# A change to a kernel

A Trainium2 kernel in raw Bass. Each change is traced through the code before it is run; then its result is given, and at the end why.

## The inputs

From the reference program:

~~~python
kernel_name = 'mk_metaformer_d4_conv_nhwc256_r4_f9f41d'
~~~

The reference program's inputs, by name, type and shape:

~~~text
x: float32 [2, 16, 16, 64]
L0_conv_in_proj_w: float32 [64, 256]
L0_conv_conv_w: float32 [128, 128, 3, 3]
L0_conv_conv_b: float32 [128]
L0_conv_xproj_w: float32 [192, 128]
L0_conv_dt_w: float32 [4, 128, 16]
L0_conv_dt_b: float32 [4, 128]
L0_conv_A_logs: float32 [4, 128, 16]
L0_conv_Ds: float32 [4, 128]
L0_conv_out_proj_w: float32 [128, 64]
L0_ffn_Wr: float32 [64, 8]
L0_ffn_br: float32 [8]
L0_ffn_ln_g: float32 [8, 64]
L0_ffn_ln_b: float32 [8, 64]
L0_ffn_W1: float32 [8, 64, 256]
L0_ffn_b1: float32 [8, 256]
L0_ffn_W2: float32 [8, 256, 64]
L0_ffn_b2: float32 [8, 64]
L1_conv_qkv_w: float32 [192, 64]
L1_conv_qkv_b: float32 [192]
L1_conv_proj_w: float32 [64, 64]
L1_conv_proj_b: float32 [64]
L1_conv_rpb: float32 [8, 13, 13]
L1_ffn_Wg: float32 [64, 8]
L1_ffn_bg: float32 [8]
L1_ffn_W1: float32 [8, 64, 256]
L1_ffn_b1: float32 [8, 256]
L1_ffn_W2: float32 [8, 256, 64]
L1_ffn_b2: float32 [8, 64]
L2_conv_W1: float32 [64, 16]
L2_conv_b1: float32 [16]
L2_conv_W2: float32 [16, 36]
L2_conv_b2: float32 [36]
L2_ffn_gate_w: float32 [64, 8]
L2_ffn_gate_b: float32 [8]
L2_ffn_w1: float32 [8, 64, 256]
L2_ffn_b1: float32 [8, 256]
L2_ffn_w2: float32 [8, 256, 64]
L2_ffn_b2: float32 [8, 64]
L3_conv_W: float32 [64, 64]
L3_ffn_gate_w: float32 [64, 16]
L3_ffn_gate_b: float32 [16]
L3_ffn_w1: float32 [16, 64, 128]
L3_ffn_w2: float32 [16, 64, 128]
L3_ffn_w3: float32 [16, 128, 64]
~~~

## The kernel

This version passes the check below. Parts that the changes do not touch are left out, as marked.

~~~python
from contextlib import ExitStack
import concourse.bass as bass
from concourse import mybir
import numpy as np
ALU = mybir.AluOpType
ACT = mybir.ActivationFunctionType
F32 = mybir.dt.float32
BF16 = mybir.dt.bfloat16
X_AXIS = mybir.AxisListType.X
P = 128
BATCH, SIDE, CH = 2, 16, 64
TOKENS = BATCH * SIDE * SIDE
TB = TOKENS // P
HALVES = P // CH
BANK = 512
IMAGES, HALF, TPI = BATCH, TOKENS // BATCH, TOKENS // BATCH // P
BIG = 1.0e30
FLT_MAX = 3.4028234663852886e38
INNER, STATE, RANK, DIRS = 128, 16, 16, 4
TILE_CH = P // STATE
GROUPS = 4
PER_GROUP = 32 // TILE_CH
SEQ = SIDE * SIDE
PAIRS_PER_DIR = GROUPS * PER_GROUP // 2
PAIRS = DIRS * PAIRS_PER_DIR
HC_SLOTS = 4
PAD = SIDE + 2
HEADS, HEAD_CH, WIN = 8, 8, 7
KEY_ROWS = 11
KEYS = KEY_ROWS * SIDE
KEY_HALF = KEYS // 2
# ... lines 32 to 38 left out
E_OF = [8, 8, 8, 16]
LN_OF_FFN = [1, 3, 5, 7]
EPS = [1e-6, 1e-5, 1e-6, 1e-5, 1e-6, 1e-5, 1e-6, 1e-5]
NORMS = [(n, im) for n in range(1, 6) for im in range(IMAGES)] + [(6, 0), (7, 0), (6, 1), (7, 1)]
RING = 8
# ... lines 44 to 54 stand in the diff
    ctx = ExitStack()
    with ctx:
        def sb(name, shape, dt=F32):
            return ctx.enter_context(nc.sbuf_tensor(name, shape, dt))
        def sem(name):
            return ctx.enter_context(nc.semaphore(name))
        ps = ctx.enter_context(nc.psum_tensor("ps", [P, 8, BANK], F32))
        def bank(i):
            return ps[:, i, :]
        def decay_banks(i):
            return ps[:, 2 * (i % 2):2 * (i % 2) + 2, :]
        def input_bank(i):
            return 6 if i == 1 else 4
# ... lines 68 to 78 stand in the diff
            return v[:, HALF * im:HALF * im + HALF]
        def of_image(im):
            return range(TPI * im, TPI * im + TPI)
# ... lines 82 to 93 left out
        state_sum = k32("state_sum").rearrange("p (m c) -> p m c", c=32)
# ... lines 95 to 99 left out
        def col(name, i=0):
            o = COLS_AT[name][0] + i
            return cols[:, o:o + 1]
        def colv(name):
            o, n = COLS_AT[name]
            return cols[:, o:o + n]
# ... lines 106 to 110 left out
        xt = sb("xt", [P, TOKENS])
        stats = sb("stats", [P, TB, 6])
        mv = sb("mv", [P, TB, 2])
        ve = sb("ve", [P, 2, TB])
        rstd = sb("rstd", [P, 2, TB])
        sq = sb("sq", [P, TB])
# ... lines 117 to 120 left out
        aneg = sb("aneg", [P, 64])
        w_out = sb("w_out", [P, CH])
        idle = sb("idle", [P, 512], BF16)
        wr = [sb(f"wr_{f}", [P, E_OF[f]]) for f in range(4)]
        b1f = sb("b1f", [P, 16])
# ... lines 126 to 131 left out
        w_pt = sb("w_pt", [P, CH])
        arena = sb("arena", [P, ARENA])
# ... lines 134 to 140 stand in the diff
        xp = view(18944 + 2048, 2 * PAD * PAD).rearrange("p (b h w) -> p b h w", b=2, h=PAD)
        states = [view(o, 1024).rearrange("p (s l) -> p s l", s=2) for o in (25088, 26112, 31232, 32256, 15616, 16640)]
        copied = [view(o, 1024).rearrange("p (s l) -> p s l", s=2) for o in (7168, 8192)]
        w_in = view(27136, 2 * INNER)
        w_conv = view(27392, TAPS * INNER).rearrange("p (s c) -> p s c", s=TAPS)
        w_xdt = view(28544, DIRS * P)[0:RANK].rearrange("p (k c) -> p k c", k=DIRS)
        w_dt = view(29056, DIRS * P)[0:RANK].rearrange("p (k c) -> p k c", k=DIRS)
        w_fdt = view(29568, DIRS * P).rearrange("p (k c) -> p k c", k=DIRS)
# ... lines 149 to 155 stand in the diff
        four = [view(6144 + 512 * q, 512) for q in range(4)]
        gate = view(9728, 1024).rearrange("p (r l) -> p r l", r=2)
        w1 = [sb("w1_0", [P, 8 * P])[:], view(11264, 1024), view(12288, 1024), view(13312, 2048)]
        w2 = [sb("w2_0", [P, 16, CH])[:]] + [view(19456 + 1024 * f, 1024).rearrange("p (b c) -> p b c", c=CH) for f in range(3)]
        qf = view(0, 1024).rearrange("p (a l) -> p a l", a=2)
        kf = view(1024, 1024).rearrange("p (a l) -> p a l", a=2)
# ... lines 162 to 171 stand in the diff
        ex = sb("ex", [P, 64]); ww = sb("ww", [P, 64]); wr1 = sb("wr1", [P, 64]); wr2 = sb("wr2", [P, 64])
# ... lines 173 to 180 left out
        spread_var, unscale_ready, half_ready = sem("spread_var"), sem("unscale_ready"), sem("half_ready")
        var_ready, rstd_ready, ln_ready = sem("var_ready"), sem("rstd_ready"), sem("ln_ready")
        xt_padded, w_i2_padded = sem("xt_padded"), sem("w_i2_padded")
        xt_ps, resid = [sem("xt_ps_0"), sem("xt_ps_1")], sem("resid")
        xt_sb = [sem("xt_sb_act"), sem("xt_sb_dve")]
        zeroed = sem("zeroed")
# ... lines 187 to 193 stand in the diff
        b1f_ready, hc_last = sem("b1f_ready"), sem("hc_last")
        bc_ps, bc_sb, diag_ready = sem("bc_ps"), sem("bc_sb"), sem("diag_ready")
        first_cols_zero, bias_half = sem("first_cols_zero"), sem("bias_half")
        dspread, uspread, exp_done = sem("dspread"), sem("uspread"), sem("exp_done")
        mul_done, scan_done, hc_done, sum_done = sem("mul_done"), sem("scan_done"), sem("hc_done"), sem("sum_done")
        gated_ready, proj_ps = sem("gated_ready"), sem("proj_ps")
# ... lines 200 to 203 left out
        logits_read = sem("logits_read")
        oh_ready, count_ps = sem("oh_ready"), sem("count_ps")
        pool_mul, copied_ps, copied_sb = sem("pool_mul"), sem("copied_ps"), sem("copied_sb")
# ... lines 207 to 219 left out
        def probs_copy(eng, u):
# ... lines 221 to 223 left out
            src, dst = bank(5 + u % 2)[0:KEY_HALF], pt[:, u % 4]
            if u % 2 == 0:
                eng.activation(dst, src, ACT.Copy).then_inc(pt_sb[0], 1)
# ... lines 227 to 232 stand in the diff
            return v.rearrange("p (h w) -> p h w", h=SIDE)
        def grid(v):
            return v.rearrange("p (b h w) -> p b h w", b=2, h=SIDE)
        def delta_u(eng, k):
            if k == 2:
                eng.wait_ge(u_ready, 1)
            elif k:
# ... lines 240 to 246 stand in the diff
                sp.dma_start(dst, src).then_inc(load[name], 16)
# ... lines 248 to 284 left out
        def _(pool):
            def norm_scale(n, im):
                tt = slice(TPI * im, TPI * im + TPI)
                pool.wait_ge(var_ready, norm_no(n, im) + 1)
                pool.tensor_tensor(rstd[:, 0, tt], ve[:, 0, tt], mhalf[:, 0, tt], ALU.pow).then_inc(rstd_ready, 1)
            def unscaled(im):
                tt = slice(TPI * im, TPI * im + TPI)
                pool.wait_ge(spread_var, im + 1)
                pool.tensor_tensor(unscale[:, tt], ve[:, 1, tt], mhalf[:, 1, tt], ALU.pow).then_inc(unscale_ready, 1)
            pool.memset(mhalf[:, 0], -0.5).then_inc(pool_step, 1)
            pool.memset(idle[:], 0.0).then_inc(pool_step, 1)
            pool.memset(xt[:], 0.0).then_inc(xt_padded, 1)
            pool.memset(xp, 0.0).then_inc(zeroed, 1)
            pool.memset(mhalf[:, 1], 0.5).then_inc(half_ready, 1)
            pool.wait_ge(pool_step, 1)
# ... lines 300 to 313 stand in the diff
                if i == 0:
                    pool.wait_ge(bc_sb, 2)
                elif i % PAIRS_PER_DIR == 0:
                    pool.wait_ge(bc_sb, 2 * k + 2)
# ... lines 318 to 340 stand in the diff
                pool.wait_ge(inverse, v + 1)
                w = pr[:, 4 * (v % 4):4 * (v % 4) + 4]
                pool.tensor_tensor(w, w, spread_last(rrec[:, 4 * v:4 * v + 4], KEYS), ALU.mult).then_inc(normed, 1)
# ... lines 344 to 355 left out
        def _(act):
            act.wait_ge(xt_padded, 1)
            def turned(n):
                m = P if n % 2 else CH
                act.wait_ge(xt_ps[0], n + 1)
                act.activation(xt[0:m, 0:HALF], turn_bank(n, 0)[0:m, 0:HALF], ACT.Copy).then_inc(xt_sb[0], 1)
# ... lines 362 to 364 left out
            act.activation(aexp[:], bank(4)[:, 0:64], ACT.Exp).then_inc(aexp_ready, 1)
# ... lines 366 to 371 stand in the diff
            act.preload_act_table_set("softplus")
            for k in range(DIRS):
                act.wait_ge(dts_ps, k + 1)
                act.activation(dd[:, k, 0], bank(k), ACT.Softplus, bias=col("dt_b", k)).then_inc(delta_ready, 1)
# ... lines 376 to 379 left out
            def input_copy(turn):
                n, s = divmod(turn, 2)
                act.wait_ge(copied_ps, turn + 1)
                if n >= 2:
                    act.wait_ge(pool_mul, n - 1)
                act.activation(copied[n % 2][:, s], bank(7), ACT.Copy).then_inc(copied_sb, 1)
            def decays(i):
# ... lines 387 to 392 stand in the diff
                    a = decay_banks(i)[:, s].rearrange("p (b l) -> p b l", b=2)[:, :, 1:SEQ]
                    act.activation(a, a, ACT.Exp, scale=aneg[:, q:q + 1]).then_inc(exp_done, 1)
            decays(0)
            bc_copy(1)
            for i in range(1, PAIRS):
# ... lines 398 to 402 left out
                if i == 2:
                    act.wait_ge(u_back_ready, 1)
                    act.activation(grid(u[:, 3]), columns_first(u[:, 1]), ACT.Copy).then_inc(u_back_ready, 1)
                if k < DIRS - 1 and ii in (4, 6):
# ... lines 407 to 412 stand in the diff
                for j in range(16):
# ... lines 414 to 428 left out
            def second_gate(f, im):
                act.wait_ge(gap, IMAGES * f + im + 1)
                if f != 2:
                    tt = slice(TPI * im, TPI * im + TPI)
                    act.activation(th[:, tt], m2[:, tt], ACT.Tanh, scale=-0.5).then_inc(gap_act, 1)
# ... lines 434 to 449 stand in the diff
            act.preload_act_table(ACT.Exp)
# ... lines 451 to 512 left out
        def _(pe):
            def keep_warm(n, into=5):
                for _ in range(n):
                    pe.matmul(bank(into), idle[:, 0:P], idle[:], start=True, stop=True)
            def turn(n, im):
                m = P if n % 2 else CH
                for t in of_image(im):
                    pe.wait_ge(ln_ready, t + 1 if n == 0 else TPI * norm_no(n, im) + TPI + t % TPI + 1)
                    last = pe.transpose(turn_bank(n, im)[0:m, (t % TPI) * P:(t % TPI + 1) * P], xn[:, t, 0:m], ident)
                last.then_inc(xt_ps[im], 1)
            def turned(n, im):
                pe.wait_ge(xt_sb[im], n + 1)
            def got(*names):
                for n in names:
                    pe.wait_ge(load[n], 16)
# ... lines 528 to 532 left out
            def folded_delta(k):
                return pe.matmul(bank(5)[:, k * P:(k + 1) * P], w_xdt[:, k], w_dt[:, k], start=True, stop=True)
            got("alog")
# ... lines 536 to 549 stand in the diff
                dy, dx = divmod(s, 3)
# ... lines 551 to 559 stand in the diff
                if q > 1:
# ... lines 561 to 566 left out
            def direct_input():
                pe.wait_ge(diag_ready, 1)
                for a in range(2):
                    pe.matmul(bank(6), d_mix[:, a], u[:, 2 * a], start=(a == 0), stop=False, skip_group_check=True)
# ... lines 571 to 576 stand in the diff
            bc_mm(0)
            def w1_block(f, blk):
                p, q = divmod(blk, 4)
                half, o = (q // 2, (2 * p + q % 2) * P) if f < 3 else (blk // 16, blk % 16 * P)
                return w1[f][CH * half:CH * half + CH, o:o + P]
            def bias_blocks(n):
# ... lines 583 to 586 left out
                half = n // 4
# ... lines 588 to 598 left out
            def delta_known(i, v):
                k, first = divmod(i, PAIRS_PER_DIR)
                if first == 0 and v == 0:
                    pe.wait_ge(delta_ready, k + 1)
# ... lines 603 to 614 stand in the diff
                last.then_inc(uspread, 1)
# ... lines 616 to 627 left out
            def spread_to_copy(turn):
                n, s = divmod(turn, 2)
                j = ON_POOL[n]
                k = j // PAIRS_PER_DIR
# ... lines 632 to 637 stand in the diff
            def sum_states(q):
# ... lines 639 to 656 stand in the diff
            spread_delta(0)
            spread_input(1)
            pe.wait_ge(bc_sb, 1)
            spread_input(0)
# ... lines 661 to 677 stand in the diff
                if i in TURNS:
                    spread_to_copy(TURNS.index(i))
# ... lines 680 to 698 stand in the diff
                    last = pe.matmul(logits_bank(f, im)[:, (t % TPI) * n:(t % TPI + 1) * n], xt[:, t * P:(t + 1) * P], wr[f][:],
                                     start=True, stop=True)
                last.then_inc(logits, 1)
            def hidden(f, im, p):
                base = 16 * (IMAGES * f + im)
                for j in (4 * p, 4 * p + 2):
                    if j >= 4:
                        pe.wait_ge(hid_ready, base + j - 2)
                    blk = 4 * p + (j % 4) // 2
                    pe.matmul(bank(1 + j % 4)[:, 0:HALF], w1_block(f, blk), img(xt[0:CH], im), start=True, stop=True)\
                      .then_inc(hid_ps, 1)
                    pe.matmul(bank(2 + j % 4)[:, 0:HALF], w1_block(f, blk + 2), img(xt[CH:P], im), start=True, stop=True)\
                      .then_inc(hid_ps, 1)
            def down(f, im, p):
                stage = IMAGES * f + im
                base = 16 * stage
                if p >= 2:
                    pe.wait_ge(yb_dve if p % 2 else yb_act, 2 * stage + p // 2)
                for q in range(4):
                    j = 4 * p + q
                    pe.wait_ge(hid_ready, base + j + 1)
                    o = CH * (q % 2)
                    last = pe.matmul(ps[o:o + CH, 5 + p % 2, 0:HALF], w2[f][:, 4 * p + 2 * (q % 2) + q // 2], hid[:, j],
                                     start=(q < 2), stop=(q >= 2), skip_group_check=True)
                last.then_inc(y_ready, 1)
            def output_turn(f, im, p):
                stage = IMAGES * f + im
                pe.wait_ge(yb_dve if p % 2 else yb_act, 2 * stage + p // 2 + 1)
                if p == 0:
                    pe.wait_ge(logits_read, stage + 1)
                    if f == 2:
                        pe.wait_ge(count_read, im + 1)
                if p < 3 and 3 * stage + p:
                    pe.wait_ge(comb, 3 * stage + p)
                for t in range(TPI):
                    last = pe.transpose(bank(7 if p < 3 else 0)[:, t * P:(t + 1) * P], yb[:, p, t * P:(t + 1) * P], ident)
                last.then_inc(y_turned, 1)
# ... lines 736 to 744 left out
            def experts(f, im, ahead):
# ... lines 746 to 757 stand in the diff
                    attention_out(1)
# ... lines 759 to 843 left out
            def values_of_four(v):
# ... lines 845 to 849 left out
                for w in range(TPI):
                    for kb in range(2):
                        for n in range(2):
                            for i, h in enumerate(pair(v + n)[1]):
                                o, c = 32 * (h % 4), HALF * (h // 4) + P * w
                                last = pe.matmul(ps[o:o + 32, 7, c:c + P], vz[:, 2 * (TPI * im + w) + kb, h],
# ... lines 856 to 862 stand in the diff
            scores(0)
            scores(1)
            pe.wait_ge(comb, 3 * IMAGES)
# ... lines 866 to 1001 left out
        def _(dve):
# ... lines 1003 to 1006 left out
            def settle():
                dve.wait_ge(dve_step, steps[0])
            def link(ins):
                mark(ins)
                settle()
            def norm(n, im):
                src = x[:, n]
                tt = slice(TPI * im, TPI * im + TPI)
                dve.wait_ge(resid, norm_no(n, im))
                for t in of_image(im):
                    mark(dve.bn_stats(stats[:, t], src[:, t]))
                settle()
                for t in of_image(im):
                    mark(dve.bn_aggr(mv[:, t], stats[:, t]))
                settle()
                if n == 1:
                    dve.tensor_scalar(ve[:, 0, tt], mv[:, tt, 1], 1.0 + EPS[1], EPS[1] * EPS[1], ALU.mult, ALU.add).then_inc(var_ready, 1)
                else:
                    dve.tensor_scalar(ve[:, 0, tt], mv[:, tt, 1], EPS[n], None, ALU.add).then_inc(var_ready, 1)
            def normed_rows(n, im):
                tt = slice(TPI * im, TPI * im + TPI)
                dve.wait_ge(rstd_ready, norm_no(n, im) + 1)
                for t in of_image(im):
                    w = 2 if n % 2 else 1
                    last = dve.tensor_scalar(xn[:, t, 0:w * CH].rearrange("p (w c) -> p w c", c=CH),
# ... lines 1032 to 1042 stand in the diff
                dve.tensor_copy(xt[0:m, HALF:], turn_bank(n, 1)[0:m, 0:HALF]).then_inc(xt_sb[1], 1)
            dve.wait_ge(load["x"], 16)
# ... lines 1045 to 1055 left out
            turned(0)
            dve.wait_ge(zeroed, 1)
# ... lines 1058 to 1065 stand in the diff
                mark(dve.tensor_scalar(d_mix[:, a], ident, col("ds", 2 * a), None, ALU.mult))
            settle()
            for a in range(2):
# ... lines 1069 to 1081 stand in the diff
            dve.wait_ge(delta_ready, DIRS)
            zero_first_columns(1)
            dve.wait_ge(bc_ps, 1)
            dve.tensor_copy(bc[:, 0, 0], bank(5)).then_inc(bc_sb, 1)
            def times_b(i):
# ... lines 1087 to 1133 stand in the diff
                ee = slice(n * im, n * im + n)
                stage = IMAGES * f + im
                dve.wait_ge(load["rows"], 16)
                dve.wait_ge(logits, stage + 1)
                from_pe = logits_bank(f, im)[:, 0:n]
                if f == 0:
# ... lines 1140 to 1142 left out
                    dve.wait_ge(logits_read, stage + 1)
                    link(dve.tensor_tensor(lg[:, ee], lg[:, ee], row(f"br_{f}")[:, 0:n], ALU.add))
                else:
                    dve.tensor_tensor(lg[:, ee], from_pe, row(f"br_{f}")[:, 0:n], ALU.add).then_inc(logits_read, 1)
# ... lines 1147 to 1152 stand in the diff
                if f == 2:
                    dve.tensor_tensor(tiles(oh16[:, ee], TPI), tiles(c1[:, ee], TPI), spread_last(i1[:, tt], e_n), ALU.is_equal)\
# ... lines 1155 to 1158 left out
                else:
# ... lines 1160 to 1165 stand in the diff
                tt = slice(TPI * im, TPI * im + TPI)
                ee = slice(n * im, n * im + n)
                stage = IMAGES * f + im
# ... lines 1169 to 1201 left out
            def weigh(f, im, src, e, out_, first, end, done):
                n, e_n = LN_OF_FFN[f], E_OF[f]
                for t in range(TPI):
                    in0 = src[:, t]
                    w = ww[:, n_weight(f, im, t, e):n_weight(f, im, t, e) + 1]
                    if not first:
                        dve.wait_ge(*added[t])
                        ins = dve.scalar_tensor_tensor(out=out_[:, t], in0=in0, scalar=w, in1=out_[:, t], op0=ALU.mult, op1=ALU.add)
                    elif f == 2:
                        ins = dve.tensor_scalar(out_[:, t], in0, w, None, ALU.mult)
                    else:
                        ins = dve.scalar_tensor_tensor(out=out_[:, t], in0=in0, scalar=w, in1=x[:, n, TPI * im + t],
# ... lines 1214 to 1253 left out
            def experts(f, im):
# ... lines 1255 to 1262 left out
                else:
                    norm(n + 1, 0)
# ... lines 1265 to 1270 stand in the diff
                if im == 0:
# ... lines 1272 to 1314 left out
            def attended(im):
                tt = slice(TPI * im, TPI * im + TPI)
                dve.wait_ge(apr_ps, im + 1)
# ... lines 1318 to 1325 stand in the diff
            masked_scores(0)
# ... lines 1327 to 1486 left out
        for half, tap in enumerate(taps):
# ... lines 1488 to 1518 left out
    w_in = a["L0_conv_in_proj_w"]
# ... lines 1520 to 1522 left out
    half = xproj.shape[0] // 2
# ... lines 1524 to 1566 left out
    of = np.where(rows < 0, 0, rows // (TAPS * CH // INV_GROUPS) * TAPS + rows % TAPS)
# ... lines 1568 to 1596 left out
~~~

## The check

Each version is built for the chip and then run in the instruction-level simulator with its race detector on. The run must end, and the outputs must be finite and agree with the reference within bounds. A version can fail by a data race, a semaphore race, a deadlock, NaN or inf, wrong values, a read of memory that it has not written, or a refusal by the build. The simulator fills memory that was never written with NaN and refuses most reads of bytes that still belong to an earlier tile.

## Change 1, to the kernel above

~~~diff
--- before.py
+++ after.py
@@ -44,11 +44,17 @@
 HC_ON_DVE = 1
 WARM_NORM = 17
 STATE_SLOTS = 6
-BIAS_AT = [23, 24, 25, 28, 29, 30, 31, 31]
+BIAS_AT = [23, 24, 24, 25, 25, 26, 26, 27]
+WHOLE = PAIRS - PAIRS_PER_DIR
+UNITS_PER_IMAGE = PAIRS_PER_DIR // IMAGES
 COPIED_AT = [(1, 2), (4, 6), (9, 10), (12, 14), (17, 18), (20, 22)]
 ON_POOL = [last + 5 for _, last in COPIED_AT]
 TURNS = [turn for both in COPIED_AT for turn in both]
 BC_AT = [PAIRS_PER_DIR * k + ii for k in range(DIRS - 1) for ii in (3, 5)]
+def image_of(i):
+    return (i - WHOLE) // UNITS_PER_IMAGE if i >= WHOLE else None
+def tiles_done(i):
+    return 2 * min(i, WHOLE) + 4 * max(i - WHOLE, 0)
 def products_by_dve(i):
     return sum(p not in ON_POOL for p in range(i + 1))
 def build(nc, d, out):
@@ -68,11 +74,15 @@
         def turn_bank(n, im):
             if n == 0:
                 return bank(im)
+            if (n, im) == (1, 0):
+                return bank(7)
             if (n, im) in ((4, 1), (5, 0)):
                 return bank(7)
             if (n, im) == (7, 0):
                 return bank(3)
             return bank(0)
+        def gated_bank(im):
+            return bank(0) if im else bank(7)
         def logits_bank(f, im):
             return bank(7) if (f, im) in ((0, 0), (2, 0), (3, 0)) else bank(0)
         def img(v, im):
@@ -134,7 +144,8 @@
         def view(at, n):
             return arena[:, at:at + n]
         u = view(0, 2048).rearrange("p (k l) -> p k l", k=DIRS)
-        zs = view(2048, 512)
+        zs = sb("zs", [P, TOKENS])[:]
+        gated = sb("gated", [P, TOKENS])[:]
         dd = view(2560, 4096).rearrange("p (k v l) -> p k v l", k=DIRS, v=2)
         spread = view(6656, PER_GROUP * P).rearrange("p (m c) -> p m c", c=P)
         bc = view(18944, 4096).rearrange("p (k v l) -> p k v l", k=DIRS, v=2)
@@ -149,7 +160,6 @@
         d_mix = view(15360, 2 * P).rearrange("p (k c) -> p k c", k=2)
         alog = view(30592, P)[0:64]
         hc = view(27136, HC_SLOTS * 1024).rearrange("p (b s l) -> p b s l", b=HC_SLOTS, s=2)
-        gated = view(2560, 512)
         hid = view(0, 16 * HALF).rearrange("p (r l) -> p r l", l=HALF)
         yb = view(4096, 8 * HALF).rearrange("p (q l) -> p q l", l=HALF)
         y_sum = view(10752, 128).rearrange("p (t c) -> p t c", c=CH)
@@ -162,10 +172,12 @@
         sm = view(5120, 16 * KEYS).rearrange("p (r k) -> p r k", r=16)
         pr = view(7936, 16 * KEYS).rearrange("p (r k) -> p r k", r=16)
         pt = view(23688, 4 * 512)[0:KEY_HALF].rearrange("p (r l) -> p r l", r=4)
-        vz = view(26248, 2048)[0:KEY_HALF].rearrange("p (u h c) -> p u h c", u=8, h=HEADS)
+        vz_all = sb("vz_all", [P, 2048])
+        vz = vz_all[0:KEY_HALF].rearrange("p (u h c) -> p u h c", u=8, h=HEADS)
         at = view(28296, 1024).rearrange("p (i l) -> p i l", i=2)
-        xpp = view(22528, 2 * PAD * PAD).rearrange("p (b h w) -> p b h w", b=2, h=PAD)
-        ih = view(23176, 512)
+        xpp_all = sb("xpp_all", [P, 2 * PAD * PAD])
+        xpp = xpp_all[:].rearrange("p (b h w) -> p b h w", b=2, h=PAD)
+        ih = sb("ih", [P, 512])[:]
         prod = view(23688, 5 * 512).rearrange("p (r l) -> p r l", r=5)
         lg = sb("lg", [P, 64]); dl = sb("dl", [P, 64]); c1 = sb("c1", [P, 64]); oh1 = sb("oh1", [P, 64])
         d2 = sb("d2", [P, 64]); g2 = sb("g2", [P, 64]); c2 = sb("c2", [P, 64]); oh2 = sb("oh2", [P, 64])
@@ -187,7 +199,7 @@
         prep_ps, fdt_ps, aexp_ready, aneg_ready = sem("prep_ps"), sem("fdt_ps"), sem("aexp_ready"), sem("aneg_ready")
         fdt_sb, bias_seen, w1_scaled = sem("fdt_sb"), sem("bias_seen"), sem("w1_scaled")
         xi_ps, z_ps, xp_ready, conv_ps, u0_ready = sem("xi_ps"), sem("z_ps"), sem("xp_ready"), sem("conv_ps"), sem("u0_ready")
-        zs_ready, z_read = sem("zs_ready"), sem("z_read")
+        zs_ready = sem("zs_ready")
         rev_ps, u_ready, dts_ps, delta_ready = sem("rev_ps"), sem("u_ready"), sem("dts_ps"), sem("delta_ready")
         delta_u_ready = [sem(f"delta_u_{k}") for k in range(DIRS)]
         u_back_ready = sem("u_back_ready")
@@ -227,6 +239,19 @@
             else:
                 eng.tensor_copy(dst, src).then_inc(pt_sb[1], 1)
         pt_sb = [sem("pt_sb_act"), sem("pt_sb_dve")]
+        def segments(v):
+            return v.rearrange("p s (j l) -> p (s j) l", l=SEQ)
+        def states_of(i):
+            h = states[i % STATE_SLOTS]
+            return h if i < WHOLE else segments(h)
+        def hc_of(i):
+            h = hc[:, i % HC_SLOTS]
+            return h if i < WHOLE else segments(h)
+        def token_row(i, v):
+            k = i // PAIRS_PER_DIR
+            if i < WHOLE:
+                return bc[:, k, v].unsqueeze(1).to_broadcast([P, 2, 2 * SEQ])
+            return img(bc[:, k, v], image_of(i)).unsqueeze(1).to_broadcast([P, 4, SEQ])
         def columns_first(v):
             return v.rearrange("p (b h w) -> p b w h", b=2, h=SIDE)
         def square_of(v):
@@ -240,7 +265,9 @@
                 eng.wait_ge(u_back_ready, 1 + k // 2)
             eng.wait_ge(delta_ready, k + 1)
             eng.tensor_tensor(dd[:, k, 1], dd[:, k, 0], u[:, k], ALU.mult).then_inc(delta_u_ready[k], 1)
-        pair_tiles = [[(2 * (i % 2) + s, (i % PAIRS_PER_DIR) // 2) for s in range(2)] for i in range(PAIRS)]
+        pair_tiles = [[(2 * (i % 2) + s, (i % PAIRS_PER_DIR) // 2) for s in range(2)] for i in range(WHOLE)]
+        four_tiles = [[[(2 * (i % 2) + s, 2 * ((i % UNITS_PER_IMAGE) // 2) + j) for s in range(2)] for j in range(2)]
+                      for i in range(PAIRS)]
         @block.sync
         def _(sp):
             def get(name, dst, src):
@@ -300,14 +327,18 @@
             pool.wait_ge(var_ready, 1)
             pool.tensor_tensor(rstd[:, 0], ve[:, 0], mhalf[:, 0], ALU.pow).then_inc(rstd_ready, 1)
             pool.memset(w_i2[:], 0.0).then_inc(w_i2_padded, 1)
+            pool.wait_ge(xp_ready, 1)
+            pool.memset(vz_all[0:KEY_HALF], 0.0).then_inc(zeroed, 1)
+            pool.memset(xpp_all[:], 0.0).then_inc(zeroed, 1)
+            pool.memset(ih, 1.0).then_inc(zeroed, 1)
             def times_b_on_pool(n):
                 j = ON_POOL[n]
                 k = j // PAIRS_PER_DIR
                 pool.wait_ge(bc_sb, 2 * k + 1)
                 pool.wait_ge(copied_sb, 2 * n + 2)
                 pool.wait_ge(hc_done, j - STATE_SLOTS + 1)
-                b_all = bc[:, k, 0].unsqueeze(1).to_broadcast([P, 2, 2 * SEQ])
-                pool.tensor_tensor(states[j % STATE_SLOTS], copied[n % 2], b_all, ALU.mult).then_inc(pool_mul, 1)
+                inputs = copied[n % 2] if j < WHOLE else segments(copied[n % 2])
+                pool.tensor_tensor(states_of(j), inputs, token_row(j, 0), ALU.mult).then_inc(pool_mul, 1)
             delta_u(pool, 2)
             for i in range(PAIRS - HC_ON_DVE):
                 k = i // PAIRS_PER_DIR
@@ -318,23 +349,20 @@
                 if i >= HC_SLOTS:
                     pool.wait_ge(sum_done, (i - HC_SLOTS) // 2 + 1)
                 pool.wait_ge(scan_done, i + 1)
-                c_all = bc[:, k, 1].unsqueeze(1).to_broadcast([P, 2, 2 * SEQ])
-                pool.tensor_tensor(hc[:, i % HC_SLOTS], states[i % STATE_SLOTS], c_all, ALU.mult).then_inc(hc_done, 1)
+                pool.tensor_tensor(hc_of(i), states_of(i), token_row(i, 1), ALU.mult).then_inc(hc_done, 1)
+                if i == PAIRS - 4:
+                    norm_scale(1, 0)
+                if i == PAIRS - 3:
+                    pool.wait_ge(half_ready, 1)
+                    unscaled(0)
                 if i == 0:
                     delta_u(pool, 1)
                 if i == 2:
                     delta_u(pool, 3)
                 if i + 5 in ON_POOL:
                     times_b_on_pool(ON_POOL.index(i + 5))
-            norm_scale(1, 0)
-            pool.wait_ge(half_ready, 1)
-            unscaled(0)
             norm_scale(1, 1)
             unscaled(1)
-            pool.wait_ge(sum_done, PAIRS // 2)
-            pool.memset(view(26248, 2048)[0:KEY_HALF], 0.0).then_inc(zeroed, 1)
-            pool.memset(view(22528, 2 * PAD * PAD), 0.0).then_inc(zeroed, 1)
-            pool.memset(ih, 1.0).then_inc(zeroed, 1)
             norm_scale(2, 0)
             norm_scale(2, 1)
             for v in range(IMAGES * HEAD_PAIRS):
@@ -366,6 +394,8 @@
             act.wait_ge(aexp_ready, 1)
             act.activation(aneg[:], aexp[:], ACT.Copy, scale=-1.0).then_inc(aneg_ready, 1)
             act.preload_act_table(ACT.Silu)
+            act.wait_ge(z_ps, 1)
+            act.activation(zs, bank(6), ACT.Silu).then_inc(zs_ready, 1)
             act.wait_ge(load["cols"], 16)
             act.wait_ge(conv_ps, 1)
             act.activation(u[:, 0], bank(3), ACT.Silu, bias=col("conv_b")).then_inc(u0_ready, 1)
@@ -387,6 +417,15 @@
                 k = i // PAIRS_PER_DIR
                 if i == 0:
                     act.wait_ge(aneg_ready, 1)
+                if i >= WHOLE:
+                    for s in range(2):
+                        act.wait_ge(dspread, tiles_done(i) + 3 + s)
+                        for j in range(2):
+                            g, m = four_tiles[i][j][s]
+                            q = 16 * k + PER_GROUP * g + m
+                            a = decay_banks(i)[:, s, SEQ * j + 1:SEQ * j + SEQ]
+                            act.activation(a, a, ACT.Exp, scale=aneg[:, q:q + 1]).then_inc(exp_done, 1)
+                    return
                 for s, (g, m) in enumerate(pair_tiles[i]):
                     act.wait_ge(dspread, 2 * i + s + 1)
                     q = 16 * k + PER_GROUP * g + m
@@ -407,6 +446,11 @@
                     bc_copy(2 * (k + 1) + (ii == 6))
                 if i - 1 in TURNS:
                     input_copy(TURNS.index(i - 1))
+                if i >= PAIRS - 4:
+                    p = i - (PAIRS - 4)
+                    act.wait_ge(bias_seen, 1)
+                    o = w1[0][:, 2 * p * P:(2 * p + 2) * P]
+                    act.activation(o, o, ACT.Copy, scale=col("ln_g", p)).then_inc(w1_scaled, 1)
             def experts(f, im, func):
                 stage = IMAGES * f + im
                 base = 16 * stage
@@ -434,16 +478,8 @@
                 else:
                     ee = slice(16 * im, 16 * im + 16)
                     act.activation(ex[:, ee], dl[:, ee], ACT.Exp).then_inc(gap_act, 1)
-            act.preload_act_table(ACT.Silu)
-            act.wait_ge(z_read, 1)
-            act.activation(zs, zs, ACT.Silu).then_inc(zs_ready, 1)
-            act.wait_ge(bias_seen, 1)
-            for p in range(4):
-                o = w1[0][:, 2 * p * P:(2 * p + 2) * P]
-                last = act.activation(o, o, ACT.Copy, scale=col("ln_g", p))
-            last.then_inc(w1_scaled, 1)
+            turned(1)
             act.preload_act_table(ACT.Gelu)
-            turned(1)
             act.wait_ge(b1f_ready, 1)
             experts(0, 0, ACT.Gelu)
             experts(0, 1, ACT.Gelu)
@@ -536,14 +572,13 @@
             pe.transpose(bank(4)[:, 0:64], alog, ident[0:64, 0:64]).then_inc(prep_ps, 1)
             got("w_xdt", "w_dt")
             folded_delta(0)
+            folded_delta(1).then_inc(fdt_ps, 1)
             got("w_in")
             for im in range(IMAGES):
                 turned(0, im)
             pe.wait_ge(xt_padded, 1)
             pe.matmul(bank(1), w_in[:, 0:INNER], xt[:], start=True, stop=True).then_inc(xi_ps, 1)
-            for k in range(1, DIRS):
-                last = folded_delta(k)
-            last.then_inc(fdt_ps, 1)
+            pe.matmul(bank(6), w_in[:, INNER:], xt[:], start=True, stop=True).then_inc(z_ps, 1)
             got("w_conv")
             pe.wait_ge(xp_ready, 1)
             for s in range(TAPS):
@@ -551,9 +586,10 @@
                 last = pe.matmul(bank(3), w_conv[:, s], xp[:, :, dy:dy + SIDE, dx:dx + SIDE],
                                  start=(s == 0), stop=(s == TAPS - 1))
             last.then_inc(conv_ps, 1)
-            pe.matmul(bank(6), w_in[:, INNER:], xt[:], start=True, stop=True).then_inc(z_ps, 1)
+            pe.wait_ge(fdt_sb, 1)
+            folded_delta(2)
+            folded_delta(3).then_inc(fdt_ps, 1)
             pe.wait_ge(u0_ready, 1)
-            pe.wait_ge(fdt_sb, 1)
             def dts(k):
                 pe.matmul(bank(k), w_fdt[:, k], u[:, 0 if k < 2 else 2], start=True, stop=True).then_inc(dts_ps, 1)
             def bc_mm(q):
@@ -571,6 +607,7 @@
             dts(0)
             dts(1)
             pe.wait_ge(u_ready, 1)
+            pe.wait_ge(fdt_sb, 2)
             dts(2)
             dts(3)
             got("w_bc")
@@ -603,12 +640,28 @@
                 elif first == 0:
                     pe.wait_ge(delta_u_ready[k], 1)
             def spread_delta(i):
+                if i >= WHOLE:
+                    for j in range(2):
+                        for s, (g, m) in enumerate(four_tiles[i][j]):
+                            rows_ = slice(32 * g, 32 * g + 32)
+                            src = img(dd[rows_, i // PAIRS_PER_DIR, 0], image_of(i))[:, 1:SEQ]
+                            dst = decay_banks(i)[:, s, SEQ * j + 1:SEQ * j + SEQ]
+                            pe.matmul(dst, spread[rows_, m], src, start=True, stop=True).then_inc(dspread, 1)
+                    return
                 for s, (g, m) in enumerate(pair_tiles[i]):
                     rows_ = slice(32 * g, 32 * g + 32)
                     src = dd[rows_, i // PAIRS_PER_DIR, 0].rearrange("p (b l) -> p b l", b=2)[:, :, 1:SEQ]
                     dst = decay_banks(i)[:, s].rearrange("p (b l) -> p b l", b=2)[:, :, 1:SEQ]
                     pe.matmul(dst, spread[rows_, m], src, start=True, stop=True).then_inc(dspread, 1)
             def spread_input(i):
+                if i >= WHOLE:
+                    for j in range(2):
+                        for s, (g, m) in enumerate(four_tiles[i][j]):
+                            rows_ = slice(32 * g, 32 * g + 32)
+                            last = pe.matmul(bank(input_bank(i) + s)[:, SEQ * j:SEQ * j + SEQ], spread[rows_, m],
+                                             img(dd[rows_, i // PAIRS_PER_DIR, 1], image_of(i)), start=True, stop=True)
+                    last.then_inc(uspread, 1)
+                    return
                 for s, (g, m) in enumerate(pair_tiles[i]):
                     rows_ = slice(32 * g, 32 * g + 32)
                     last = pe.matmul(bank(input_bank(i) + s), spread[rows_, m], dd[rows_, i // PAIRS_PER_DIR, 1], start=True, stop=True)
@@ -632,6 +685,14 @@
                 pe.wait_ge(delta_u_ready[k], 1)
                 pe.wait_ge(bc_sb, 2 + sum(at < TURNS[turn] for at in BC_AT))
                 pe.wait_ge(copied_sb, turn) if turn else pe.wait_ge(u_back_ready, 1)
+                if j >= WHOLE:
+                    for half in range(2):
+                        g, m = four_tiles[j][half][s]
+                        rows_ = slice(32 * g, 32 * g + 32)
+                        last = pe.matmul(bank(7)[:, SEQ * half:SEQ * half + SEQ], spread[rows_, m],
+                                         img(dd[rows_, k, 1], image_of(j)), start=True, stop=True)
+                    last.then_inc(copied_ps, 1)
+                    return
                 g, m = pair_tiles[j][s]
                 rows_ = slice(32 * g, 32 * g + 32)
                 pe.matmul(bank(7), spread[rows_, m], dd[rows_, k, 1], start=True, stop=True).then_inc(copied_ps, 1)
@@ -639,18 +700,26 @@
                 for i in (2 * q, 2 * q + 1):
                     if i < PAIRS - HC_ON_DVE:
                         pe.wait_ge(hc_done, i + 1)
-                    for s, (g, m) in enumerate(pair_tiles[i]):
+                    for s in range(2):
                         if i >= PAIRS - HC_ON_DVE:
                             pe.wait_ge(hc_last, 2 * (i - (PAIRS - HC_ON_DVE)) + s + 1)
-                        last = pe.matmul(ps[32 * g:32 * g + 32, 6, :], state_sum[:, m], hc[:, i % HC_SLOTS, s],
-                                         start=False, stop=(q == PAIRS // 2 - 1), skip_group_check=True)
+                        if i < WHOLE:
+                            g, m = pair_tiles[i][s]
+                            last = pe.matmul(ps[32 * g:32 * g + 32, 6, :], state_sum[:, m], hc[:, i % HC_SLOTS, s],
+                                             start=False, stop=False, skip_group_check=True)
+                            continue
+                        for j in range(2):
+                            g, m = four_tiles[i][j][s]
+                            last = pe.matmul(img(ps[32 * g:32 * g + 32, 6, :], image_of(i)), state_sum[:, m],
+                                             hc[:, i % HC_SLOTS, s, SEQ * j:SEQ * j + SEQ],
+                                             start=False, stop=(i % UNITS_PER_IMAGE == UNITS_PER_IMAGE - 1), skip_group_check=True)
                 last.then_inc(sum_done, 1)
             def add_zeros():
                 for _ in range(3):
                     pe.matmul(bank(6), idle[:, 0:P], idle[:], start=False, stop=False, skip_group_check=True)
             got("spread")
             pe.wait_ge(aexp_ready, 1)
-            pe.wait_ge(z_read, 1)
+            pe.wait_ge(zs_ready, 1)
             delta_known(0, 1)
             pe.wait_ge(first_cols_zero, 1)
             delta_known(0, 0)
@@ -661,17 +730,31 @@
             pe.wait_ge(mul_done, 1)
             bc_mm(1)
             got("c16")
+            def project_gated(im):
+                got("w_out")
+                pe.wait_ge(gated_ready, im + 1)
+                for t in of_image(im):
+                    last = pe.matmul(gated_bank(im)[:, (t % TPI) * CH:(t % TPI + 1) * CH], gated[:, t * P:(t + 1) * P], w_out[:],
+                                     start=True, stop=True)
+                last.then_inc(proj_ps, 1)
             for i in range(PAIRS):
                 k, ii = divmod(i, PAIRS_PER_DIR)
+                if i == PAIRS - 3:
+                    pe.wait_ge(b1f_ready, 1)
+                    project_gated(0)
                 if i + 1 < PAIRS:
                     spread_ahead(i + 1)
+                if i == PAIRS - 2:
+                    turn(1, 0)
                 if i == 0:
                     reversed_input()
                     direct_input()
-                elif i not in BIAS_AT or i % 2 == 0:
+                else:
                     add_zeros()
-                if i >= 3 and i % 2:
+                if i >= 3 and i % 2 and i < PAIRS - 4:
                     sum_states((i - 3) // 2)
+                if i == PAIRS - 4:
+                    sum_states((i - 2) // 2)
                 if k < DIRS - 1 and ii in (3, 5):
                     pe.wait_ge(copied_sb, sum(turn < i for turn in TURNS))
                     bc_mm(2 * (k + 1) + (ii == 5))
@@ -680,19 +763,6 @@
                 for n, pair_no in enumerate(BIAS_AT):
                     if pair_no == i:
                         bias_blocks(n)
-            pe.wait_ge(mul_done, products_by_dve(PAIRS - 1))
-            keep_warm(6, 5)
-            sum_states(PAIRS // 2 - 1)
-            got("w_out")
-            for im in range(IMAGES):
-                pe.wait_ge(gated_ready, im + 1)
-                for t in of_image(im):
-                    last = pe.matmul(bank(1 + im)[:, (t % TPI) * CH:(t % TPI + 1) * CH], gated[:, t * P:(t + 1) * P], w_out[:],
-                                     start=True, stop=True)
-                last.then_inc(proj_ps, 1)
-            keep_warm(WARM_NORM, 5)
-            turn(1, 0)
-            turned(1, 0)
             def logits_of(f, im):
                 n = E_OF[f]
                 for t in of_image(im):
@@ -746,12 +816,8 @@
                 n = LN_OF_FFN[f]
                 stage = IMAGES * f + im
                 got(f"wr_{f}", f"w2_{f}", f"w1_{f}")
-                if stage == 0:
-                    pe.wait_ge(w1_scaled, 1)
                 if im == 0:
                     hidden(f, 0, 0)
-                if stage == 0:
-                    logits_of(0, 0)
                 if f == 2:
                     position_count(im)
                 if stage == 2:
@@ -856,7 +922,31 @@
                                                  pt[:, 2 * n + i, (2 * w + kb) * P:(2 * w + kb + 1) * P],
                                                  start=(kb == 0), stop=(kb == 1), skip_group_check=True)
                 last.then_inc(pv, 2)
-            experts(0, 0, lambda: hidden(0, 1, 0))
+            got("wr_0", "w2_0", "w1_0")
+            turned(1, 0)
+            logits_of(0, 0)
+            sum_states(PAIRS // 2 - 2)
+            pe.wait_ge(w1_scaled, 4)
+            pe.wait_ge(scan_done, PAIRS)
+            hidden(0, 0, 0)
+            sum_states(PAIRS // 2 - 1)
+            hidden(0, 0, 1)
+            project_gated(1)
+            down(0, 0, 0)
+            hidden(0, 0, 2)
+            down(0, 0, 1)
+            output_turn(0, 0, 0)
+            turn(1, 1)
+            hidden(0, 0, 3)
+            down(0, 0, 2)
+            turned(1, 1)
+            logits_of(0, 1)
+            output_turn(0, 0, 1)
+            down(0, 0, 3)
+            hidden(0, 1, 0)
+            output_turn(0, 0, 2)
+            pe.wait_ge(logits_read, 2)
+            output_turn(0, 0, 3)
             experts(0, 1, lambda: queries_keys(0))
             got("w_v", "w_pr")
             projected_values(0)
@@ -1032,11 +1122,12 @@
                                              x[:, n, t].unsqueeze(1).to_broadcast([P, w, CH]),
                                              mv[:, t, 0:1], rstd[:, 0, t:t + 1], ALU.subtract, ALU.mult)
                     last.then_inc(ln_ready, 1)
-                if n == 1:
-                    link(dve.tensor_scalar(ve[:, 1, tt], mv[:, tt, 1], EPS[1], None, ALU.add))
-                    link(dve.reciprocal(sq[:, tt], ve[:, 1, tt]))
-                    link(dve.tensor_tensor(sq[:, tt], sq[:, tt], mv[:, tt, 1], ALU.mult))
-                    dve.tensor_scalar(ve[:, 1, tt], sq[:, tt], EPS[1], None, ALU.add).then_inc(spread_var, 1)
+            def spread_variance(im):
+                tt = slice(TPI * im, TPI * im + TPI)
+                link(dve.tensor_scalar(ve[:, 1, tt], mv[:, tt, 1], EPS[1], None, ALU.add))
+                link(dve.reciprocal(sq[:, tt], ve[:, 1, tt]))
+                link(dve.tensor_tensor(sq[:, tt], sq[:, tt], mv[:, tt, 1], ALU.mult))
+                dve.tensor_scalar(ve[:, 1, tt], sq[:, tt], EPS[1], None, ALU.add).then_inc(spread_var, 1)
             def turned(n):
                 m = P if n % 2 else CH
                 dve.wait_ge(xt_ps[1], n + 1)
@@ -1058,8 +1149,11 @@
             dve.wait_ge(xi_ps, 1)
             dve.tensor_copy(xp[:, :, 1:SIDE + 1, 1:SIDE + 1],
                             bank(1).rearrange("p (b h w) -> p b h w", b=2, h=SIDE)).then_inc(xp_ready, 1)
-            dve.wait_ge(fdt_ps, 1)
-            dve.tensor_copy(w_fdt.rearrange("p k c -> p (k c)"), bank(5)).then_inc(fdt_sb, 1)
+            def folded_copy(part):
+                dve.wait_ge(fdt_ps, part + 1)
+                dve.tensor_copy(w_fdt[:, 2 * part:2 * part + 2].rearrange("p k c -> p (k c)"),
+                                bank(5)[:, 2 * P * part:2 * P * part + 2 * P]).then_inc(fdt_sb, 1)
+            folded_copy(0)
             dve.wait_ge(load["cols"], 16)
             dve.wait_ge(load["c32"], 16)
             for a in range(2):
@@ -1069,13 +1163,12 @@
                 last = dve.scalar_tensor_tensor(out=d_mix[:, a], in0=anti, scalar=col("ds", 2 * a + 1),
                                                 in1=d_mix[:, a], op0=ALU.mult, op1=ALU.add)
             last.then_inc(diag_ready, 1)
+            folded_copy(1)
             dve.wait_ge(u0_ready, 1)
             dve.tensor_copy(grid(u[:, 2]), columns_first(u[:, 0])).then_inc(u_ready, 1)
             def zero_first_columns(n):
                 dve.memset(ps[:, 2 * n:2 * n + 2, :].rearrange("p s (b l) -> p (s b) l", l=SEQ)[:, :, 0:1], 0.0)\
                    .then_inc(first_cols_zero, 1)
-            dve.wait_ge(z_ps, 1)
-            dve.tensor_copy(zs, bank(6)).then_inc(z_read, 1)
             delta_u(dve, 0)
             dve.wait_ge(delta_ready, 2)
             zero_first_columns(0)
@@ -1087,47 +1180,52 @@
                 dve.wait_ge(uspread, 2 - i if i < 2 else products_by_dve(i))
                 if i == 1 or i % PAIRS_PER_DIR == 0:
                     dve.wait_ge(bc_sb, 2 * (i // PAIRS_PER_DIR) + 1)
-                b_all = bc[:, i // PAIRS_PER_DIR, 0].unsqueeze(1).to_broadcast([P, 2, 2 * SEQ])
                 if i >= STATE_SLOTS:
                     dve.wait_ge(hc_done, i - STATE_SLOTS + 1)
                 b0 = input_bank(i)
-                dve.tensor_tensor(states[i % STATE_SLOTS], ps[:, b0:b0 + 2, :], b_all, ALU.mult).then_inc(mul_done, 1)
-            times_b(1)
-            times_b(0)
-            for i in range(PAIRS):
-                if 1 <= i < PAIRS - 1 and i + 1 not in ON_POOL:
-                    times_b(i + 1)
-                if i in ON_POOL:
-                    dve.wait_ge(pool_mul, ON_POOL.index(i) + 1)
-                else:
-                    dve.wait_ge(mul_done, max(products_by_dve(i), 2))
-                dve.wait_ge(exp_done, 2 * i + 2)
-                h = states[i % STATE_SLOTS].rearrange("p s l -> p (s l)")
-                dve.tensor_tensor_scan(h, decay_banks(i).rearrange("p s l -> p (s l)"), h,
-                                       0.0, ALU.mult, ALU.add).then_inc(scan_done, 1)
-            c_all = bc[:, DIRS - 1, 1].unsqueeze(1).to_broadcast([P, 2, 2 * SEQ])
-            for i in range(PAIRS - HC_ON_DVE, PAIRS):
-                dve.wait_ge(scan_done, i + 1)
-                dve.wait_ge(sum_done, (i - HC_SLOTS) // 2 + 1)
-                for s in range(2):
-                    dve.tensor_tensor(hc[:, i % HC_SLOTS, s], states[i % STATE_SLOTS][:, s], c_all[:, s], ALU.mult).then_inc(hc_last, 1)
-            dve.wait_ge(bias_seen, 1)
-            dve.tensor_tensor(b1f[:], bank(7)[:, 0:16], colv("b1_0"), ALU.add).then_inc(b1f_ready, 1)
-            dve.wait_ge(sum_done, PAIRS // 2)
-            dve.wait_ge(zs_ready, 1)
-            for im in range(IMAGES):
-                dve.tensor_tensor(img(gated, im), img(bank(6), im), img(zs, im), ALU.mult).then_inc(gated_ready, 1)
+                inputs = ps[:, b0:b0 + 2, :]
+                dve.tensor_tensor(states_of(i), inputs if i < WHOLE else segments(inputs), token_row(i, 0), ALU.mult).then_inc(mul_done, 1)
             def add(n, im, src, sem_, count):
                 tt = slice(TPI * im, TPI * im + TPI)
                 dve.wait_ge(sem_, count)
                 dve.tensor_tensor(x[:, n + 1, tt], x[:, n, tt], src[:, 0:TPI * CH].rearrange("p (t c) -> p t c", t=TPI), ALU.add)\
                    .then_inc(resid, 1)
-            add(0, 0, bank(1), proj_ps, 1)
-            norm(1, 0)
-            add(0, 1, bank(2), proj_ps, 2)
-            normed_rows(1, 0)
-            norm(1, 1)
-            def router_top(f, im):
+            def gate_states(im):
+                dve.wait_ge(sum_done, PAIRS // 2 if im else (WHOLE + UNITS_PER_IMAGE) // 2)
+                dve.wait_ge(zs_ready, 1)
+                dve.tensor_tensor(img(gated, im), img(bank(6), im), img(zs, im), ALU.mult).then_inc(gated_ready, 1)
+            times_b(1)
+            times_b(0)
+            for i in range(PAIRS):
+                if i == PAIRS - 3:
+                    gate_states(0)
+                if i == PAIRS - 2:
+                    normed_rows(1, 0)
+                if 1 <= i < PAIRS - 1 and i + 1 not in ON_POOL:
+                    times_b(i + 1)
+                if i == PAIRS - 4:
+                    dve.wait_ge(bias_seen, 1)
+                    dve.tensor_tensor(b1f[:], bank(7)[:, 0:16], colv("b1_0"), ALU.add).then_inc(b1f_ready, 1)
+                if i == PAIRS - 3:
+                    add(0, 0, gated_bank(0), proj_ps, 1)
+                    norm(1, 0)
+                if i == PAIRS - 2:
+                    spread_variance(0)
+                if i in ON_POOL:
+                    dve.wait_ge(pool_mul, ON_POOL.index(i) + 1)
+                else:
+                    dve.wait_ge(mul_done, max(products_by_dve(i), 2))
+                dve.wait_ge(exp_done, tiles_done(i + 1))
+                h = states[i % STATE_SLOTS].rearrange("p s l -> p (s l)")
+                dve.tensor_tensor_scan(h, decay_banks(i).rearrange("p s l -> p (s l)"), h,
+                                       0.0, ALU.mult, ALU.add).then_inc(scan_done, 1)
+            last_c = img(bc[:, DIRS - 1, 1], 1).unsqueeze(1).to_broadcast([P, 2, SEQ])
+            for i in range(PAIRS - HC_ON_DVE, PAIRS):
+                dve.wait_ge(scan_done, i + 1)
+                dve.wait_ge(sum_done, (i - HC_SLOTS) // 2 + 1)
+                for s in range(2):
+                    dve.tensor_tensor(hc_of(i)[:, 2 * s:2 * s + 2], states_of(i)[:, 2 * s:2 * s + 2], last_c, ALU.mult).then_inc(hc_last, 1)
+            def router_max(f, im):
                 e_n = E_OF[f]
                 n = TPI * e_n
                 tt = slice(TPI * im, TPI * im + TPI)
@@ -1147,6 +1245,12 @@
                     dve.wait_ge(logits_read, stage + 1)
                 link(dve.tensor_reduce(m1[:, tt], tiles(lg[:, ee], TPI), X_AXIS, ALU.max))
                 link(dve.tensor_tensor(tiles(dl[:, ee], TPI), tiles(lg[:, ee], TPI), spread_last(m1[:, tt], e_n), ALU.subtract))
+            def router_first(f, im):
+                e_n = E_OF[f]
+                n = TPI * e_n
+                tt = slice(TPI * im, TPI * im + TPI)
+                ee = slice(n * im, n * im + n)
+                settle()
                 link(dve.scalar_tensor_tensor(out=c1[:, ee], in0=dl[:, ee], scalar=0.0, in1=rank_of[e_n][:, 0:n],
                                               op0=ALU.is_ge, op1=ALU.mult))
                 link(dve.tensor_reduce(i1[:, tt], tiles(c1[:, ee], TPI), X_AXIS, ALU.max))
@@ -1160,6 +1264,9 @@
                     link(dve.scalar_tensor_tensor(out=d2[:, ee], in0=oh1[:, ee], scalar=-BIG, in1=dl[:, ee],
                                                   op0=ALU.mult, op1=ALU.add))
                     dve.tensor_reduce(m2[:, tt], tiles(d2[:, ee], TPI), X_AXIS, ALU.max).then_inc(gap, 1)
+            def router_top(f, im):
+                router_max(f, im)
+                router_first(f, im)
             def router_second(f, im):
                 e_n = E_OF[f]
                 n = TPI * e_n
@@ -1265,6 +1372,8 @@
                     router_second(f, 1)
                     normed_rows(n + 1, 0)
                     router_weights(f, 1)
+                outputs_weighed(f, im)
+            def outputs_weighed(f, im):
                 biased_output(f, im, 1)
                 combine(f, im, 0)
                 combine(f, im, 1)
@@ -1318,8 +1427,17 @@
                 settle()
                 dve.tensor_tensor(x[:, 3, tt], with_bias(im)[0], bank(0)[:, 0:TPI * CH].rearrange("p (t c) -> p t c", t=TPI), ALU.add)\
                    .then_inc(resid, 1)
-            router_top(0, 0)
-            experts(0, 0)
+            router_max(0, 0)
+            gate_states(1)
+            router_first(0, 0)
+            add(0, 1, gated_bank(1), proj_ps, 2)
+            norm(1, 1)
+            router_second(0, 0)
+            normed_rows(1, 1)
+            router_weights(0, 0)
+            turned(1)
+            spread_variance(1)
+            outputs_weighed(0, 0)
             experts(0, 1)
             norm(2, 1)
             dve.wait_ge(load["rpb"], 16)
~~~

### Trace

1. Hunks in diff order.
- Constants: `BIAS_AT` moves earlier. WHOLE = 24, UNITS_PER_IMAGE = 4, plus `image_of` and `tiles_done`.
- Banks: turn (1,0) goes to bank 7. `gated_bank` is 7 for image 0 and 0 for image 1.
- SBUF: `zs`, `gated`, `vz_all`, `xpp_all`, `ih` leave the arena.
- `z_read` is removed.
- Helpers: `segments`, `states_of`, `hc_of`, `token_row`, `four_tiles`.
- Pool: three memsets follow `xp_ready`. Norm work enters the pair loop.
- ACT: Silu of z from bank 6, four tile exps per late pair, and `w1_scaled` now counts 4.
- PE: z before conv, folded deltas in two parts, per-image spreads and sums, projection inside the loop, first expert stage unrolled.
- DVE: `spread_variance`, `folded_copy`, `gate_states`, the router split, and work interleaved at pairs 28 to 30.

2. Tile coverage of direction 3. For i%4 = 0, 1, 2, 3, `four_tiles` gives g {0,1},{2,3},{0,1},{2,3} with m {0,1},{0,1},{2,3},{2,3}. That is sixteen distinct tiles per image. Pairs 24-27 serve image 0, and 28-31 image 1. `segments` puts (s, j) at row 2s+j, matching `hc[:, slot, s, SEQ*j:...]` and the decay slice `[:, s, SEQ*j+1:...]`. Columns 0 and 256 of each decay bank are still the memset zeros, so the scan restarts at each segment.

3. Can ACT exponentiate a tile not yet written, or collide with PE? PE order is (j0,s0), (j0,s1), (j1,s0), (j1,s1). For i=24, ACT waits `dspread` 51, then 52. At 51 both s0 tiles are complete, and the only outstanding matmul is in the other bank. DVE waits `tiles_done(25)` = 52 exps; for i=31, `tiles_done(32)` = 80 = 48+32. The counts agree. Two `start=True` matmuls in one bank clear bits only, not data, as the Trainium skill's PSUM page states, so the first segment and zero columns survive.

4. Pool pair 27. `times_b_on_pool(5)` is issued at Pool i=22, waits `hc_done` 22 (23 are issued) and uses segmented operands. PE's copy turns 10 and 11 write both halves of bank 7 from `four_tiles[27][half][s]`, with one increment each. Shapes are [P,4,256] throughout.

5. Early part. z lands in bank 6 and ACT reads it. PE waits `zs_ready` before `spread_input(1)` writes banks 6 and 7. `folded_delta(0)` and `(1)` give `fdt_ps` 1. PE waits `fdt_sb` 1 before it writes bank 5 again, so the DVE read cannot collide. `dts(2)` follows `fdt_sb` 2. DVE reaches `folded_copy(1)` before `u0_ready`; to feed it PE needs no DVE signal later than `fdt_sb` 1, so there is no cycle.

6. `zeroed`: DVE's wait of 1 for `xp` is met by the `xp` memset, Pool's first increment of it; the later memsets only raise it further. Pool's `pool.wait_ge(xp_ready, 1)` puts those memsets after the DVE write that follows this wait. New tensors are first written under their new names: `vz_all`, `xpp_all` and `ih` by Pool, `zs` by ACT and `gated` by DVE. They add 2048+2048+8192+2592+2048 = 16928 bytes; the total cannot be formed because ARENA and several tensors are left out.

7. Bank 6 with `gate_states(0)`. Sums: i=27 issues q=12 (count 13), and i=28 issues q=13 (count 14), covering pairs 26 and 27. DVE waits (24+4)//2 = 14. Could `add_zeros` collide with the DVE read? At i=28 it precedes `sum_states(13)`. At i=29 PE first runs `pe.wait_ge(gated_ready, im + 1)`. The read is closed off. Some image groups never see `stop=True`; hardware allows a synchronised read mid-group, and those matmuls carry `skip_group_check=True`.

8. Bank 7 chain: bias blocks finish at i=27, and DVE i=28 reads bank 7 and raises `b1f_ready`. PE i=29 waits for it, then projects image 0. DVE `add` waits `proj_ps` 1, and `turn(1, 0)` waits `ln_ready`, after that add. ACT copies to xt, PE waits `xt_sb[0]`, and only then writes the logits. Ordered.

9. Deadlock hunt, pairs 28-31. DVE i=29 gates, takes pair 30's product (PE supplies it before the projection), adds, norms and scans 29. Pool after hc 28 waits for that variance; hc 28 itself needed `sum_done` 13 and `scan_done` 29. DVE i=30 needs `rstd_ready`, which Pool gives without scan 30. PE `spread_ahead(31)` stands before `turn(1,0)`; its own waits are partly left out, but products of 30 and scan 29 were issued at DVE i=29. Pool's `unscaled(0)` after hc 29 needs `spread_var` 1, issued at DVE i=30 before scan 30. Pool hc 30 needs `sum_done` 14, already given. No loop appears.

10. hc slots: pair 31 on DVE overwrites pair 27's slot and waits `sum_done` 14, which includes 27. The slices `2*s:2*s+2` match `last_c` [P,2,256]. PE waits `hc_last` s+1 before both j halves.

11. ACT scaling of w1: i=28..31 wait `bias_seen`, four increments; PE waits 4. `hidden(0,0,0)` writes banks 1-4 after `scan_done` 32, which follows `times_b(31)`'s read of banks 4 and 5. `hid` covers arena 0-4096 and `yb` 4096-6144, over `u` and `dd`; PE's readers of those precede the matmul that releases Gelu. `gated` no longer overlaps `hid`.

12. Unrolled stage 0. `sum_states(15)` precedes `hidden(0,0,1)`, so DVE's `gate_states(1)` (count 16) does not depend on ACT's `hid_ready`. `project_gated(1)` waits `gated_ready` 2, so `down(0,0,1)` into bank 6 follows the gate's read. Bank 0 goes projection, add, `turn(1,1)` (after `ln_ready`), DVE copy, logits, `logits_read` 2, then output turn 3. `hidden(0,1,0)` follows `down(0,0,3)`, which waited `hid_ready` 16.

13. Does `turn(1,1)` close a cycle? It needs `normed_rows(1, 1)`, behind `router_second(0, 0)`; it is `router_weights(0, 0)`, issued after those rows, that presumably waits for ACT's gate. PE has issued hidden blocks through p=2, i.e. j 0 to 11. Where ACT's gate stands among them is left out. The DVE side, `router_first` before `add(0,1)`, supplies `gap` in time.

14. `spread_variance(1)` follows `turned(1)`; Pool's `unscaled(1)` waits `spread_var` 2 and holds nothing DVE needs before. `mv` of image 1 is untouched since `norm(1,1)`. The sync engine's load waits over the arena are left out; if they use `sum_done` 16 they still hold.

15. Weighing: every printed count and bank handover closes. The riskiest new access is the mid-accumulation read of bank 6 by `gate_states(0)`, closed by PE's `gated_ready` wait in `project_gated(0)`. Residual risk lies in unseen ACT and sync lines and in space. The forecast is a pass.

Verdict before the run: it passes the check (chance of passing: 77 in 100).

### Result

The version passed the check. It also gave the right result on a Trainium2 chip.

## Why change 1 passed

A near version failed with a data race:

~~~text
RaceCondition: Single-core race (core 0)
READ(wr_0) without proper synchronization with prior op WRITE(wr_0) that updates l_wr_0 to 16, but this READ only waited on l_wr_0 >= 0. The prior op is SDMA packets on HWDGE queue of SP (qSPDynamicHW) engines 0,1,2,3,4,5,6,7,8,9,10,11,12,13,14,15 (#15 on engine 0).
Prior Instruction I-67 :  SP DMACopy out=[dt.float32@wr_0_set:[[8, 128], [1, 8]]] in=[dt.float32@in_wr_0_set:[[8, 128], [1, 8]]] queue=qSPDynamicHW mode=Copy oob_is_err=True cce_op=AluOpType.bypass single_packet=False ant_dge_precooked=True  update:S[l_wr_0]+=16
[cut]
~~~

From that version to this one:

~~~diff
--- before.py
+++ after.py
@@ -923,8 +923,8 @@
                                                  start=(kb == 0), stop=(kb == 1), skip_group_check=True)
                 last.then_inc(pv, 2)
+            got("wr_0", "w2_0", "w1_0")
             turned(1, 0)
             logits_of(0, 0)
             sum_states(PAIRS // 2 - 2)
-            got("wr_0", "w2_0", "w1_0")
             pe.wait_ge(w1_scaled, 4)
             pe.wait_ge(scan_done, PAIRS)
~~~

The change takes stage 0 of the PE's expert work out of `experts(f, im, ahead)`. There, `got(f"wr_{f}", f"w2_{f}", f"w1_{f}")` stood ahead of `logits_of(0, 0)`. The unrolled block therefore needs its own wait on the loads, and it begins with `got("wr_0", "w2_0", "w1_0")`. `got` does `pe.wait_ge(load[n], 16)`, and `logits_of` uses `wr[f][:]` as a matmul operand.

The near version had the same call after `logits_of(0, 0)` and `sum_states(PAIRS // 2 - 2)`. Its message says that a read of `wr_0` waited only on `l_wr_0 >= 0`, while the SP copy that writes it raises `l_wr_0` to 16. The printed part of the message names the write, I-67, but not the reading instruction; that is likely the first matmul of `logits_of(0, 0)`. `turned(1, 0)` waits for the activations in `xt`, and orders nothing about the router weights.

The rule comes from the message and from the Trainium skill's DMA page: only the full increment of 16 means that all data has landed. Issuing the load early does not replace the wait. Moving the one line cleared the reported race, and the version passed the simulator and gave the right result on a chip. Whether the near version would read stale weights on a chip is not run.

The trace in hindsight. The counts recount correctly: 52 and 80 exps, 16928 bytes, sums 13 and 14, `hid_ready` 16. The near miss shows a gap: step 12 walks the unrolled stage without asking which line waits for `wr_0`, `w2_0` and `w1_0`, though the PE's `experts` no longer runs for that stage. Step 15's "every printed count and bank handover closes" does not cover load semaphores. Steps 7, 8 and 9 closed the other real risks, the bank 6 and 7 handovers and the late pair loop. Step 13 rested on a guess ("presumably waits for ACT's gate") and left-out lines, and steps 6, 9 and 14 left space, `spread_ahead` waits and sync loads open. The pass settles those doubts for this version.

To carry over. When a stage is unrolled out of a helper that began with load waits, check for each loaded operand that its wait precedes the first instruction on that engine that reads it, above all when a reader such as a router matmul now comes first.
